# A change to a kernel

A Trainium2 kernel in raw Bass. Each change is traced through the code before it is run; then its result is given, and at the end why.

## The inputs

From the reference program:

~~~python
kernel_name = 'mk_gps_d2_gnn_r16_cf0e25'
~~~

The reference program's inputs, by name, type and shape:

~~~text
x: float32 [3125, 256]
src: int32 [100000]
dst: int32 [100000]
edge_weight: float32 [100000]
L0_gnn_eps: float32 [1]
L0_gnn_W1: float32 [256, 512]
L0_gnn_b1: float32 [512]
L0_gnn_W2: float32 [512, 256]
L0_gnn_b2: float32 [256]
L0_gnn_gamma: float32 [256]
L0_gnn_beta: float32 [256]
L0_mix_t: float32 [4]
L0_mix_w_qkv: float32 [256, 384]
L0_mix_mem_kv: float32 [2, 4, 32, 4]
L0_mix_w_out: float32 [128, 256]
L0_mix_b_out: float32 [256]
L0_mix_g_out: float32 [256]
L0_mix_g_pre: float32 [256]
L0_ffn_Wg: float32 [8, 256]
L0_ffn_bg: float32 [8]
L0_ffn_W1: float32 [8, 1024, 256]
L0_ffn_b1: float32 [8, 1024]
L0_ffn_W2: float32 [8, 256, 1024]
L0_ffn_b2: float32 [8, 256]
L1_gnn_W1: float32 [256, 256]
L1_gnn_b1: float32 [256]
L1_gnn_W2: float32 [256, 256]
L1_gnn_b2: float32 [256]
L1_mix_w_qkv: float32 [1536, 256]
L1_mix_w_out: float32 [256, 512]
L1_mix_b_out: float32 [256]
L1_ffn_Wr: float32 [256, 8]
L1_ffn_W1s: float32 [256, 1024]
L1_ffn_b1s: float32 [1024]
L1_ffn_W2s: float32 [1024, 256]
L1_ffn_b2s: float32 [256]
L1_ffn_W1p: float32 [8, 256, 1024]
L1_ffn_b1p: float32 [8, 1024]
L1_ffn_W2p: float32 [8, 1024, 256]
L1_ffn_b2p: float32 [8, 256]
~~~

## The kernel

This version passes the check below. Parts that the changes do not touch are left out, as marked.

~~~python
from contextlib import ExitStack
import concourse.bass as bass
from concourse import mybir
F32 = mybir.dt.float32
I32 = mybir.dt.int32
BF16 = mybir.dt.bfloat16
F32R = mybir.dt.float32r
ALU = mybir.AluOpType
ACT = mybir.ActivationFunctionType
AX = mybir.AxisListType.X
AXY = mybir.AxisListType.XY
N = 3125
D = 256
T = 25
G = 7
# ... lines 16 to 22 left out
WG = 13
FIRSTS = 784
WN = WG * 128
# ... lines 26 to 57 left out
def program(nc, ctx, a, out):
    at, sems = {}, {}
    def S(name):
        if name not in sems:
            sems[name] = ctx.enter_context(nc.semaphore(name))
        return sems[name]
# ... lines 64 to 88 left out
    CB = sb("CB", [128, 128 * 4 + 8 + 1 + 32 + WG + 128 + T + 2])
# ... lines 90 to 92 left out
    w2h = CB[:, 553:553 + WG]
    iota = CB[:, 553 + WG:681 + WG]
    number = CB[:, 681 + WG:681 + WG + T]
    none = [CB[:, 681 + WG + T + q:682 + WG + T + q] for q in range(2)]
# ... lines 97 to 133 left out
    firstf = r1_all[:, 2640:3424]
    below = h_all[:, 0:WG * 392].bitcast(BF16).rearrange("p (g n) -> p g n", g=WG)
    rowi = r1_all[:, 0:WN].bitcast(I32).rearrange("p (g n) -> p g n", g=WG)
    rowf = DR[:, 0:WN].rearrange("p (g n) -> p g n", g=WG)
    edges = h_all[:, 0:3 * WN].rearrange("p (g n k) -> p g n k", g=WG, k=3)
    edges_i = h_all[:, 0:3 * WN].bitcast(I32).rearrange("p (g n k) -> p g n k", g=WG, k=3)
    edst, esrc = edges_i[:, :, :, 0], edges_i[:, :, :, 1]
    wrel, wlo, eew = edges[:, :, :, 0], edges[:, :, :, 1], edges[:, :, :, 2]
    wok, whii = (t.rearrange("p (g n) -> p g n", g=WG) for t in (r1_all[:, 0:WN], wide_wb[:, 8540:8540 + WN]))
    wkey = wok
    wprod = [wide_wb[:, i:i + 128] for i in range(2944, 2944 + 2 * WN, 128)]
    pick = small[:, 0:92]
    cnt4, row4, beg4 = (pick[:, i * WG:(i + 1) * WG] for i in range(3))
    row4i, beg4i = (pick[:, i * WG:(i + 1) * WG].bitcast(I32) for i in (3, 4))
    inside, goodc, middle = pick[:, 65:66], pick[:, 66:67], pick[:, 67:68]
    ALL_INSIDE = float(2 * EDGES - 128 * WN)
    deg2 = small[:, 970:970 + 2 * WG].rearrange("p (g r) -> p g r", r=2)
    def keys(t, o):
        return t[:, o:o + WINDOWS].bitcast(BF16).rearrange("p (w two) -> p w two", two=2)
    lo2, key2 = keys(DR, 1600), keys(DR, 0)
    PARTS = 3
    parts2 = [t[:, o:o + PARTS * n].bitcast(BF16).rearrange("p (w k two) -> p w k two", k=PARTS, two=2)
              for t, o, n in ((WB, 6400, 512), (r1_all, 2528, 512), (r1_all, 0, 512), (r1_all, 1536, WINDOWS - 1536))]
    left = [WB[:, 6400 + WINDOWS:6400 + WINDOWS + 512], h_all[:, 3 * WN:3 * WN + 512],
            WB[:, 6400 + WINDOWS:6400 + WINDOWS + 512], r1_all[:, 1853:2365]]
    iota16 = r1_all[:, 1764:1828].bitcast(BF16)
    slot16 = r1_all[:, 1828:1853].bitcast(BF16)
    zero = wa[:, :]
    def loads_act(e):
        e.dma_start(CB[:, :], a["consts"]).then_inc(S("consts"), 16)
    def x_tiles_sp(e, t0, t1, name):
        e.dma_start(X[:, t0:t1, :], a["x"][t0 * 128:t1 * 128, :].rearrange("(t p) d -> p t d", p=128)).then_inc(S(name), 16)
    def early_sp(e):
        x_tiles_sp(e, 0, 4, "x_in0")
        e.dma_start(gw, a["m_wqkv"].rearrange("(c p) n -> p c n", p=128)).then_inc(S("w_in"), 16)
        e.dma_start(cols[:, 0:16], a["cols"]).then_inc(S("w_in"), 16)
        e.dma_start(memk, a["m_mk"]).then_inc(S("w_in"), 16)
        e.dma_start(memkT[:, :], a["m_mkT"]).then_inc(S("w_in"), 16)
        e.dma_start(memvT[:, 0:128], a["m_mvT"]).then_inc(S("w_in"), 16)
        e.dma_start(epsc, a["eps"].partition_broadcast(128)).then_inc(S("w_in"), 16)
        x_tiles_sp(e, 4, 8, "x_re")
        x_tiles_sp(e, 8, 12, "x_out1")
        e.dma_start(firsts, a["first"].partition_broadcast(128)).then_inc(S("first"), 16)
        x_tiles_sp(e, 12, 24, "x_in1")
        e.dma_start(wo0, a["m_wout"]).then_inc(S("x_in1"), 16)
        e.dma_start(bout0, a["m_bout"].partition_broadcast(128)).then_inc(S("x_in1"), 16)
        e.dma_start(gout0, a["m_gout"].partition_broadcast(128)).then_inc(S("x_in1"), 16)
        e.wait_ge(S("set"), 1)
        e.dma_start(X[0:LAST, T - 1, :], a["x"][(T - 1) * 128:N, :]).then_inc(S("x_in1"), 16)
    def late_sp(e):
        e.wait_ge(S("fill"), 16 * NF)
        e.dma_start(w1, a["g_w1"].rearrange("(c p) n -> p c n", p=128)).then_inc(S("w_late"), 16)
        e.dma_start(w2, a["g_w2"].rearrange("(c p) n -> p c n", p=128)).then_inc(S("w_late"), 16)
        e.dma_start(wg[0][:, :, :], a["f0_wg"].rearrange("p (c n) -> p c n", c=2)).then_inc(S("w_late"), 16)
        e.dma_start(wg[1][:, :, :], a["f1_wg"].rearrange("p (c n) -> p c n", c=2)).then_inc(S("w_late"), 16)
        e.dma_start(gc[0][:, :, :], a["c_w1"].rearrange("(c p) n -> p c n", p=128)).then_inc(S("w_late"), 16)
        e.dma_start(gc[1][:, :, :], a["c_w2"].rearrange("(c p) n -> p c n", p=128)).then_inc(S("w_late"), 16)
        e.dma_start(bout1, a["l_bout"].partition_broadcast(128)).then_inc(S("w_late"), 16)
        e.dma_start(bg, a["f0_bg"].partition_broadcast(128)).then_inc(S("w_late"), 16)
    PADS = [d[NP + 128 * q:NP + 128 * (q + 1), :] for d in (XD, Y, out) for q in range(2)]
    UNCOVERED = NP - 8 * OCTETS
    NF = len(PADS) + 1
    BACK = [0, 2, 4, 9, 17, T]
    def back_of(g):
        return slice(BACK[g], BACK[g + 1])
    def out_landed(i):
        return 16 * ((i % 4 == 0) + i // 4 + 1)
    def zero_sp(e):
        e.wait_ge(S("set"), 2)
        for view in PADS:
            e.dma_start(view, zero[:, 0:D]).then_inc(S("fill"), 16)
        e.dma_start(AW[:, 8 * OCTETS:NP].rearrange("(h p) d -> p h d", p=128),
                    zero[:, 0:T * UNCOVERED].rearrange("p (h d) -> p h d", d=UNCOVERED)).then_inc(S("fill"), 16)
    def sets_dve(e, c):
        e.memset(X[:, T - 1, :], 0.0).then_inc(S("set"), 1)
        e.memset(zero, 0.0).then_inc(S("set"), 1)
        e.memset(memvT[:, 128:129], 1.0).then_inc(S("set"), 1)
        e.memset(ones[:, :], 1.0).then_inc(S("set"), 1)
        c.add(e.memset(middle, -1.5))
        e.wait_ge(S("consts"), 16)
# ... lines 214 to 221 stand in the diff
        e.wait_ge(S("set"), 5)
    def counts_dve(e, c, gs):
        for g in gs:
            c.add(e.tensor_scalar(below[:, g, :], firstf, w2h[:, g:g + 1], None, ALU.is_lt, ALU.add, accum_out=cnt4[:, g:g + 1]))
    def windows_dve(e, c):
        c.wait()
        c.add(e.tensor_scalar(row4[:, 0:COUNTED], cnt4[:, 0:COUNTED], 1.0, 0.0, ALU.subtract, ALU.max))
        e.wait_ge(S("mix0_act"), M0A_KEXP)
        c.add(e.tensor_scalar(row4[:, COUNTED:WG], cnt4[:, COUNTED:WG], 0.5, FIRSTS / 2 - 1, ALU.mult, ALU.add))
        c.wait()
        c.add(e.tensor_scalar(row4[:, COUNTED:WG], row4[:, COUNTED:WG], 0.0, None, ALU.max))
        c.wait()
        e.tensor_copy(row4i, row4).then_inc(S("rows"), 1)
    def windows_act(e, gs):
        e.wait_ge(S("set"), 5)
        for g in gs:
            e.activation(below[:, g, :], firstf, ACT.Sign, scale=-1.0, bias=w2h[:, g:g + 1],
                         accum_out=cnt4[:, g:g + 1]).then_inc(S("mix0_act"), 1)
    def begins_dve(e, c):
        e.wait_ge(S("drow"), 16 * WG)
        for g in range(WG):
            c.add(e.tensor_scalar(rowf[:, g, :], rowi[:, g, :], w2h[:, g:g + 1], None, ALU.is_lt, ALU.add, accum_out=beg4[:, g:g + 1]))
        c.wait()
        c.add(e.scalar_tensor_tensor(beg4, row4, 128.0, beg4, ALU.mult, ALU.add))
        c.wait()
        e.tensor_copy(beg4i, beg4).then_inc(S("rows"), 1)
    def windows_pool(e):
        e.wait_ge(S("rows"), 1)
        for g in range(WG):
# ... lines 251 to 257 stand in the diff
    def weights_dve(e):
        for g in range(WG):
            for r in range(2):
                e.scalar_tensor_tensor(wprod[2 * g + r], wrel[:, g, :], r + 1.0, eew[:, g, :], ALU.is_equal, ALU.mult,
                                       accum_out=deg2[:, g, r:r + 1]).then_inc(S("fold"), 1)
    def degrees_pool(e):
        e.wait_ge(S("fold"), 2 * WG)
        e.wait_ge(S("good"), 1)
        e.tensor_scalar(deg2, deg2, goodc, None, ALU.mult).then_inc(S("degrees"), 1)
        e.wait_ge(S("degrees"), 1)
        e.dma_start(DEG.rearrange("(g p r) -> p g r", g=WG, r=2), deg2).then_inc(S("deg_out"), 16)
    def place_dve(e, g):
        return e.tensor_scalar(wrel[:, g, :], edst[:, g, :], w2h[:, g:g + 1], -0.5, ALU.subtract, ALU.subtract)
    def places_dve(e, c):
        e.wait_ge(S("edges"), 16 * WG)
        for g in range(WG - 1):
            c.add(place_dve(e, g))
        c.wait()
        place_dve(e, WG - 1).then_inc(S("mix0_dve"), 1)
    def places_act(e):
        e.wait_ge(S("mix0_dve"), M0V_REL + 1)
        e.activation(wok, wrel, ACT.Square, bias=middle).then_inc(S("mix0_act"), 1)
        e.wait_ge(S("mix0_act"), M0A_PLACES + 1)
        e.activation(sc_all[:, 0:WN], r1_all[:, 0:WN], ACT.Sign, scale=-1.0, bias=ones[:, 0:1],
                     accum_out=inside).then_inc(S("inside"), 1)
    def shift_dve(e, c):
        c.add(e.tensor_scalar(whii.bitcast(I32), esrc, 7, None, ALU.logical_shift_right))
    def places_in_tiles_dve(e, c):
        c.wait()
        e.scalar_tensor_tensor(wlo, whii.bitcast(I32), -128.0, esrc, ALU.mult, ALU.add).then_inc(S("wkey"), 1)
    def tiles_dve(e, c):
        e.wait_ge(S("wkey"), 1)
        c.add(e.scalar_tensor_tensor(whii, whii.bitcast(I32), 2.0, wrel, ALU.mult, ALU.add))
    def keys_dve(e, c):
        c.wait()
        e.wait_ge(S("inside"), 1)
        e.scalar_tensor_tensor(wkey, wok, 0.25, whii, ALU.is_le, ALU.mult).then_inc(S("wkey"), 1)
    FILLS = 4
    def windows_of(f):
        return slice(512 * f, min(512 * f + 512, WINDOWS))
    def twice(v):
        return v.unsqueeze(2).to_broadcast([128, v.shape[1], 2])
    def fill_of(f):
        o = windows_of(f)
        return B[4 + f][:, 0:o.stop - o.start]
    def part_of(f):
        o = windows_of(f)
        return B[6 + f % 2][:, 0:o.stop - o.start]
    def turn_keys_pe(e, v, f, bank):
        for g in range(4 * f, min(4 * f + 4, WG)):
            m = e.transpose(B[bank][:, (g - 4 * f) * 128:(g - 4 * f + 1) * 128], v[:, g, :], ident)
        return m
    def places_pe(e):
        e.wait_ge(S("wkey"), 1)
        for f in range(FILLS):
            turn_keys_pe(e, wlo, f, 4 + f).then_inc(S("keyT"), 1)
    def keys_pe(e, half):
        e.wait_ge(S("wkey"), 2)
        for f in (2 * half, 2 * half + 1):
            if half:
                e.wait_ge(S("key16"), f - 1)
            else:
                e.wait_ge(S("lo16"), FILLS)
            turn_keys_pe(e, wkey, f, 6 + f % 2).then_inc(S("keyT"), 1)
    def total_pe(e):
        e.wait_ge(S("set"), 4)
        e.wait_ge(S("inside"), 1)
        e.matmul(B[3][:, 0:1], ones[:, :], inside, start=True, stop=True).then_inc(S("total"), 1)
    def good_dve(e):
        e.wait_ge(S("total"), 1)
        e.tensor_scalar(goodc, B[3][:, 0:1], ALL_INSIDE, None, ALU.is_equal).then_inc(S("good"), 1)
        e.tensor_scalar(flagi[0:1, 0:1], B[3][0:1, 0:1], ALL_INSIDE, None, ALU.is_equal).then_inc(S("good"), 1)
    def keys_act(e):
        for f in range(FILLS):
            e.wait_ge(S("keyT"), f + 1)
            e.copy(lo2[:, windows_of(f), :], twice(fill_of(f))).then_inc(S("lo16"), 1)
    def keys16_act(e, half):
        e.wait_ge(S("good"), 1)
        for f in (2 * half, 2 * half + 1):
            e.wait_ge(S("keyT"), FILLS + f + 1)
            e.activation(key2[:, windows_of(f), :], twice(part_of(f)), ACT.Copy, scale=goodc).then_inc(S("key16"), 1)
    def turn_weights_pe(e, f):
        if f == 0:
            e.wait_ge(S("edges"), 16 * WG)
# ... lines 342 to 361 left out
        e.copy(parts2[f][:, :, 1, :], twice(rest_of(f))).then_inc(S("lo16"), 1)
    def second_rest_dve(e, f):
        e.wait_ge(S("lo16"), act_step(f, 1))
        e.tensor_tensor(rest_of(f), rest_of(f), parts2[f][:, :, 1, 0], ALU.subtract).then_inc(S("key16"), 1)
    def lows_act(e, f):
        e.wait_ge(S("key16"), dve_step(f, 1))
        e.copy(parts2[f][:, :, 2, :], twice(rest_of(f))).then_inc(S("lo16"), 1)
    st6 = small[:, 100:250].rearrange("p (t k) -> p t k", k=6)
    mv = small[:, 250:300].rearrange("p (t k) -> p t k", k=2)
    rstd = small[:, 300:325]
    nbias = small[:, 350:375]
    PAIRS = (T + 1) // 2
    def pair(p):
        return 2 * p, min(2, T - 2 * p)
    def add_pe(e, k, p, ready):
        t0, n = pair(p)
        ready(t0, n)
        if p >= 2:
            e.wait_ge(S("xadd"), PAIRS * (k // 2) + p - 1)
        for j in range(n):
            for c in range(2):
                t = e.transpose(B[4 + p % 2][:, j * D + c * 128:j * D + (c + 1) * 128],
                                (XT, H)[k // 2][:, c, (t0 + j) * 128:(t0 + j + 1) * 128], ident)
        t.then_inc(S("addT"), 1)
    def add_dve(e, k, p):
        t0, n = pair(p)
        e.wait_ge(S("addT"), PAIRS * (k // 2) + p + 1)
        e.tensor_tensor(X[:, t0:t0 + n, :], X[:, t0:t0 + n, :],
                        B[4 + p % 2][:, 0:n * D].rearrange("p (t d) -> p t d", d=D), ALU.add).then_inc(S("xadd"), 1)
        e.wait_ge(S("xadd"), PAIRS * (k // 2) + p + 1)
    def normed(k, g):
        return (2 * T + G) * k + 2 * (normed_tiles(k, g)[-1] + 1) + g + 1
    def statistics_dve(e, k, g, ready):
        ts = normed_tiles(k, g)
        n = normed(k, g) - 1 - 2 * len(ts)
        for t in ts:
            ready(t)
            e.bn_stats(st6[:, t, :], X[:, t, :]).then_inc(S("norm"), 1)
        for j, t in enumerate(ts):
            e.wait_ge(S("norm"), n + j + 1)
            e.bn_aggr(mv[:, t, :], st6[:, t, :]).then_inc(S("norm"), 1)
        e.wait_ge(S("norm"), n + 2 * len(ts))
    def norm_dve(e, k, ready, spare=None):
        for g in range(G):
            ts, i = normed_tiles(k, g), G * k + g + 1
            o = slice(ts[0], ts[-1] + 1)
            statistics_dve(e, k, g, ready)
            e.tensor_scalar(rstd[:, o], mv[:, o, 1], 1.0, 1e-5, ALU.mult, ALU.add).then_inc(S("var"), 1)
            e.wait_ge(S("std"), i)
            e.reciprocal(rstd[:, o], rstd[:, o]).then_inc(S("norm"), 1)
            e.wait_ge(S("norm"), normed(k, g))
            e.scalar_tensor_tensor(nbias[:, o], mv[:, o, 0], -1.0, rstd[:, o], ALU.mult, ALU.mult).then_inc(S("nb"), 1)
            if g:
                turn_dve(e, k, g - 1)
            if spare is not None:
                spare(g)
        turn_dve(e, k, G - 1)
    def norm_act(e, k, spare=None):
        for g in range(G):
            ts, i = normed_tiles(k, g), G * k + g + 1
            o = slice(ts[0], ts[-1] + 1)
            e.wait_ge(S("var"), i)
            e.sqrt(rstd[:, o], rstd[:, o]).then_inc(S("std"), 1)
            e.wait_ge(S("nb"), i)
            for t in ts:
                e.activation(XN[:, t, :], X[:, t, :], ACT.Identity, scale=rstd[:, t:t + 1],
                             bias=nbias[:, t:t + 1]).then_inc(S("xn"), 1)
            if g:
                turn_act(e, k, g - 1)
            if spare is not None:
                spare(g)
        turn_act(e, k, G - 1)
    def turn_pe(e, k, g):
        ts = normed_tiles(k, g)
        for c in range(2):
            bk = B[(2 * g + c) % 4]
            if g >= 2:
                e.wait_ge(S(f"xt{c}"), G * k + g - 1)
            for j, t in enumerate(ts):
                if c == 0:
# ... lines 442 to 448 stand in the diff
        e.copy(XT[:, 0, ts[0] * 128:(ts[-1] + 1) * 128], B[2 * g % 4][:, 0:len(ts) * 128]).then_inc(S("xt0"), 1)
        if g in BOTH.get(k, ()):
            e.wait_ge(S("xT"), 2 * (G * k + g) + 2)
            e.copy(XT[:, 1, ts[0] * 128:(ts[-1] + 1) * 128], B[(2 * g + 1) % 4][:, 0:len(ts) * 128]).then_inc(S("xt1"), 1)
    def turn_dve(e, k, g):
        if g in BOTH.get(k, ()):
            return
        ts = normed_tiles(k, g)
        e.wait_ge(S("xT"), 2 * (G * k + g) + 2)
        e.tensor_copy(XT[:, 1, ts[0] * 128:(ts[-1] + 1) * 128], B[(2 * g + 1) % 4][:, 0:len(ts) * 128]).then_inc(S("xt1"), 1)
    def scores_pe(e, k, g):
        e.wait_ge(S("xt0"), G * k + g + 1)
        e.wait_ge(S("xt1"), G * k + g + 1)
        for t in normed_tiles(k, g):
            for c in range(2):
                m = e.matmul(B[7][:, t * 8:t * 8 + 128].rearrange("p (r k) -> p r k", k=8), XT[:, c, t * 128:(t + 1) * 128],
                             wg[k // 2][:, c, :].unsqueeze(1).to_broadcast([128, 16, 8]),
                             start=(c == 0), stop=(c == 1), skip_group_check=True)
        if g == G - 1:
            m.then_inc(S("score"), 1)
    def warm_pe(e, bank, n):
        for _ in range(n):
            e.matmul(B[bank][:, 0:128], ident, tri, start=True, stop=True)
    def norm_pe(e, k, ready=None):
        for g in range(G):
            if ready is not None:
                for p in range(2 * g, min(2 * g + 2, PAIRS)):
                    add_pe(e, k, p, ready)
            if g:
                turn_pe(e, k, g - 1)
            if ready is None:
                warm_pe(e, 7, 6)
            if ready is not None and g >= 2:
                scores_pe(e, k, g - 2)
        turn_pe(e, k, G - 1)
        if ready is not None:
            scores_pe(e, k, G - 2)
            scores_pe(e, k, G - 1)
    def x_added(e, k):
        def ready(t):
            if t == 0 and k == 1:
                e.wait_ge(S("x_re"), 96)
            if t % 2 == 0:
                add_dve(e, k, t // 2)
        return ready
    def x_back(e):
        def ready(t):
            if t in BACK:
                e.wait_ge(S(f"sp{BACK.index(t)}"), 16)
        return ready
    class Group:
        def __init__(self, wide, base, space, n):
            self.wide, self.base, self.space, self.n = wide, base, space, n
        def rows_of_blocks(self, k):
            o = self.base + k * self.space
            return self.wide[:, o:o + (128 + k) * self.n].rearrange("p (t c) -> p t c", c=128 + k)
        def q(self):
            return self.rows_of_blocks(0)
        def k(self, n):
            return self.rows_of_blocks(1)[:, 0:n, 0:128]
        def one(self):
            return self.rows_of_blocks(2)[:, :, 128:129]
        def tile(self, i, k):
            o = self.base + k * self.space + (128 + k) * i
            return self.wide[:, o:o + 128 + (k == 2)]
        def qkv(self, i):
            o, s = self.base + 128 * i, self.space + i
            return self.wide[:, o:o + 3 * s].rearrange("p (k c) -> p k c", c=s)[:, :, 0:128]
    wide_r1 = nc.alloc_sbuf_tensor_at("wide_r1", [128, 4096], F32, offset=at["R1"])
    sections = [Group(wide_wb, 0, 2838, 22), Group(wide_r1, 2048, 388, 3)]
    QT = [sections[t // 22].tile(t % 22, 0) for t in range(T)]
    KT = [sections[t // 22].tile(t % 22, 1) for t in range(T)]
    VT = [sections[t // 22].tile(t % 22, 2) for t in range(T)]
    groups = [(sections[0].q()[:, 0:11, :], sections[0].k(22)[:, 0:11, :], 0, 11),
              (sections[0].q()[:, 11:22, :], sections[0].k(22)[:, 11:22, :], 11, 11),
              (sections[1].q(), sections[1].k(3), 22, 3)]
    q_all, k_all = sections[0].q(), sections[0].k(22)
    stretches = [(q_all[:, a0:a0 + n, :], k_all[:, a0:a0 + n, :], a0, n) for a0, n in ((0, 11), (11, 6), (17, 5))] + groups[2:]
    SUBTRACTED = (1, 3, 4)
    sd = small[:, 300:350].rearrange("p (k t) -> p k t", k=2)
    rs = small[:, 832:857]
    grow = small[:, 325:350]
    qm, qd = small[:, 375:475], small[:, 475:575]
    km, kb, kmore = small[:, 575:703], small[:, 704:832], small[:, 100:228]
    k2 = small[:, 904:906]
    s2, r2 = small[:, 906:931], small[:, 931:956]
    cwo = yob[1][:, 0, :]
    qt = [SC[:, i, :] for i in range(2)]
    junk = [yob[0][:, 0, :], yob[0][:, 1, :], yob[1][:, 1, :], SC[:, 2, 0:D]]
    LENGTHS = {2: slice(0, 12), 4: slice(12, 20), 6: slice(20, T)}
    M0P_KMAX, M0P_KALL, M0P_CTX, M0P_MASKED, M0P_CWO = range(5)
    M0A_KEXP, M0A_MEM, M0A_PLACES = WG - COUNTED, WG - COUNTED + 4, WG - COUNTED + 5
    M0V_W, M0V_RS, M0V_GROW, M0V_KMAX, M0V_DIAG, M0V_KSUB, M0V_MEM, M0V_REL, M0V_MASKED, M0V_CTX, M0V_CWO = (
        0, 2, 5, 6, 7, 8, 12, 13, 14, 15, 16)
    HEAD_SCALE = 32 ** -0.5
    def rows_of(t):
        return 128 if t < T - 1 else LAST
    def full_of(t0, n):
        return n if t0 + n < T else n - 1
    def qk_bank(t):
        return B[4 + t % 4]
    def out_bank(t):
        return B[2 + 2 * (t // 4 % 2) + t % 4 // 2]
    def out_of(t):
        return out_bank(t)[:, t % 2 * D:(t % 2 + 1) * D]
    def tiles_evacuated(g):
        return range(4 * (g - 2), T if g == G - 1 else 4 * (g - 1)) if g >= 2 else range(0)
    def first_norm_dve(e, c):
        for g in range(G):
            ts, i = tiles_of(g), g + 1
            o = slice(ts[0], ts[-1] + 1)
            if g == 0:
                e.wait_ge(S("x_in0"), 16)
                e.wait_ge(S("set"), 4)
            if g == 1:
                e.wait_ge(S("x_re"), 16)
            if g == 2:
                e.wait_ge(S("x_out1"), 16)
            if g == 3:
                e.wait_ge(S("x_in1"), 80)
            statistics_dve(e, 0, g, lambda t: None)
# ... lines 570 to 575 stand in the diff
                    e.tensor_scalar(gw[:, k, :], gw[:, k, :], gprec[:, k:k + 1], None, ALU.mult).then_inc(S("mix0_dve"), 1)
            e.wait_ge(S("std"), i)
            e.reciprocal(rstd[:, o], rstd[:, o]).then_inc(S("norm"), 1)
            e.wait_ge(S("norm"), normed(0, g))
# ... lines 580 to 597 stand in the diff
    def lengths_dve(e, c, o):
        c.add(e.tensor_scalar(rs[:, o], sd[:, 1, o], 1e-30, None, ALU.max))
        c.wait()
        c.add(e.reciprocal(rs[:, o], rs[:, o]))
        c.wait()
        c.add(e.tensor_tensor(rs[:, o], rs[:, o], mv[:, o, 1], ALU.mult))
        c.wait()
        c.add(e.tensor_tensor(rs[:, o], rs[:, o], sd[:, 1, o], ALU.add))
        c.wait()
        c.add(e.tensor_tensor(rs[:, o], rs[:, o], rstd[:, o], ALU.mult))
        c.wait()
        c.add(e.tensor_scalar(rs[:, o], rs[:, o], 0.5, 1e-12 / 16, ALU.mult, ALU.max))
        c.wait()
        e.reciprocal(rs[:, o], rs[:, o]).then_inc(S("mix0_dve"), 1)
    def first_norm_act(e):
        for g in range(G):
            ts, i = tiles_of(g), g + 1
# ... lines 615 to 632 stand in the diff
        e.activation(sections[t // 22].qkv(t % 22), qk_bank(t)[:, 0:384].rearrange("p (k c) -> p k c", k=3), ACT.Copy,
                     scale=rs[:, t:t + 1]).then_inc(S("qkv"), 1)
    def first_norm_pe(e):
        turn_pe(e, 0, 0)
        first_products_pe(e, 0)
        turn_pe(e, 0, 1)
        for g in range(2, G):
            turn_pe(e, 0, g)
            first_products_pe(e, g - 1)
        first_products_pe(e, G - 1)
    def first_products_pe(e, g):
        if g == 0:
            e.wait_ge(S("mix0_dve"), M0V_W + 2)
        e.wait_ge(S("xt0"), g + 1)
        e.wait_ge(S("xt1"), g + 1)
        for t in tiles_of(g):
            if t >= 4:
                e.wait_ge(S("qkv"), t - 3)
            e.matmul(qk_bank(t)[:, 0:384], XT[:, 0, t * 128:(t + 1) * 128], gw[:, 0, :], start=True, stop=False)
            e.matmul(qk_bank(t)[:, 0:384], XT[:, 1, t * 128:(t + 1) * 128], gw[:, 1, :], start=False, stop=True).then_inc(S("qk"), 1)
    def mix0_pe(e):
        e.wait_ge(S("mix0_dve"), M0V_KMAX + 1)
        e.transpose(B[0][:, 0:128], km, ident).then_inc(S("mix0_pe"), 1)
        e.wait_ge(S("mix0_dve"), M0V_DIAG + 1)
        e.matmul(B[1][:, 0:128], ones[:, :], km, start=True, stop=True).then_inc(S("mix0_pe"), 1)
        warm_pe(e, 2, 24)
        e.wait_ge(S("mix0_act"), M0A_MEM + 1)
        e.wait_ge(S("mix0_act"), M0A_KEXP + 4)
        e.matmul(B[2][:, 0:129], memkT[:, :], memvT[:, :], start=True, stop=False)
        for t in range(T):
            r = rows_of(t)
            m = e.matmul(B[2][:, 0:129], KT[t][0:r, 0:128], VT[t][0:r, 0:129], start=False, stop=(t == T - 1))
        m.then_inc(S("mix0_pe"), 1)
        e.wait_ge(S("mix0_dve"), M0V_MASKED + 1)
        e.transpose(B[0][:, 0:128], km, ident).then_inc(S("mix0_pe"), 1)
        e.wait_ge(S("mix0_dve"), M0V_CTX + 1)
        e.matmul(B[1][:, 0:D], kb, wo0, start=True, stop=True).then_inc(S("mix0_pe"), 1)
        places_pe(e)
        total_pe(e)
        for j in range(G + 1):
            if j < G:
                e.wait_ge(S("qn"), tiles_of(j)[-1] // 11 + 1)
                if j == 1:
                    e.wait_ge(S("mix0_dve"), M0V_CWO + 1)
                if j >= 2:
                    e.wait_ge(S("qt"), j - 1)
                for k, t in enumerate(tiles_of(j)):
                    m = e.transpose(B[j % 2][:, k * 128:(k + 1) * 128], QT[t], ident)
                m.then_inc(S("qT"), 1)
            if j:
                outs_pe(e, j - 1)
            if j in (1, 2):
                keys_pe(e, j - 1)
            if j in TURNED:
                turn_weights_pe(e, TURNED.index(j))
    TURNED = (2, 3, 5, 6)
    def outs_pe(e, j):
        e.wait_ge(S("qt"), j + 1)
        if j == 1:
            e.wait_ge(S("lo16"), 2)
        for k, t in enumerate(tiles_of(j)):
            if t % 2 == 0 and t >= 8:
                e.wait_ge(S("xmix"), t // 2 - 3)
            e.matmul(out_of(t), qt[j % 2][:, k * 128:(k + 1) * 128], cwo, start=(k % 2 == 0), stop=True,
                     skip_group_check=True).then_inc(S("ot"), 1)
    def q_exp_act(e, i):
        q = groups[i][0]
        e.wait_ge(S("qsub"), SUBTRACTED[i])
        e.activation(q, q, ACT.Exp).then_inc(S("qexp"), 1)
    def x_sum_act(e, tiles):
        for t in tiles:
            e.activation(X[:, t, :], X[:, t, :], ACT.Identity, scale=grow[:, t:t + 1], bias=nbias[:, t:t + 1]).then_inc(S("xsum"), 1)
    def mix0_act(e):
        e.wait_ge(S("mix0_dve"), M0V_GROW + 1)
        q_exp_act(e, 0)
        q_exp_act(e, 1)
        x_sum_act(e, range(0, 8))
        q_exp_act(e, 2)
        for i, (_, k, t0, n) in enumerate(groups):
            e.wait_ge(S("mix0_dve"), M0V_KSUB + i + 1)
# ... lines 713 to 747 left out
    def q_sub_dve(e, c, i):
        q, _, t0, n = stretches[i]
        gq = q.rearrange("p t (h d) -> p t h d", d=32)
        m4 = qm[:, t0 * 4:(t0 + n) * 4].rearrange("p (t h) -> p t h", h=4)
        e.wait_ge(S("qkv"), t0 + n)
        c.add(e.tensor_reduce(m4, gq, AX, ALU.max))
        c.wait()
        e.tensor_tensor(gq, gq, m4.unsqueeze(3).to_broadcast([128, n, 4, 32]), ALU.subtract).then_inc(S("qsub"), 1)
# ... lines 756 to 767 left out
        to = kmore if i else km
# ... lines 769 to 774 left out
    def mix0_dve(e, c):
        for i in (1, 2):
            q_sub_dve(e, c, i)
# ... lines 778 to 789 left out
        q_sub_dve(e, c, 3)
# ... lines 791 to 959 left out
    def sums_dve(e, b):
        n = columns_of(b)
        to = XT[:, :, 128 * b:128 * b + n]
        if b == 0:
            e.wait_ge(S("gate"), 1)
            e.wait_ge(S("qk"), T)
# ... lines 966 to 1032 left out
    def count_act(e):
        highs_act(e, 2)
        for b in range(T + 6):
            for i in range(8):
                if has_batch(b, i):
                    hots_act(e, 8 * b + i)
                if b == 0 and 1 <= i < 6:
                    if i == 1:
                        e.wait_ge(S("fold"), 2 * WG)
# ... lines 1042 to 1095 left out
    def count_pool(e):
# ... lines 1097 to 1101 left out
        with e.Else():
            e.wait_ge(S("xd_out"), 80)
            e.wait_ge(S("qk"), T)
# ... lines 1105 to 1870 left out
    def split_act(e, g):
        e.wait_ge(S("xt0"), 2 * G + g + 1)
        e.wait_ge(S("xt1"), 2 * G + g + 1)
# ... lines 1874 to 1948 left out
    def mix1_pe(e):
        e.wait_ge(S("xt0"), 3 * G)
        e.wait_ge(S("xt1"), 3 * G)
# ... lines 1952 to 2167 left out
    def last_add_pe(e, g):
        ts = normed_tiles(3, g)
        e.wait_ge(S("conv"), 2 * PB + 2 * (g + 1))
        if g:
            e.wait_ge(S("xadd"), PAIRS + g)
            e.wait_ge(S("xt1"), G * 3 + g)
# ... lines 2174 to 2188 left out
    def last_scores_pe(e, g):
        e.wait_ge(S("xt0"), G * 3 + g + 1)
        e.wait_ge(S("xt1"), G * 3 + g + 1)
# ... lines 2192 to 2236 left out
    def last_turn_dve(e, g):
        ts = normed_tiles(3, g)
        e.wait_ge(S("xT"), 2 * (G * 3 + g) + 2)
        e.tensor_copy(XT[:, 1, ts[0] * 128:(ts[-1] + 1) * 128], B[turn_banks(g)[1]][:, 0:len(ts) * 128]).then_inc(S("xt1"), 1)
# ... lines 2241 to 2289 left out
    def sp_program(e):
        early_sp(e)
        e.wait_ge(S("qk"), T)
        e.wait_ge(S("edges"), 16 * WG)
# ... lines 2294 to 2455 left out
def _layout(i):
# ... lines 2457 to 2470 left out
    window = np.arange(WG)[None, :] * 128 + k[:, None]
# ... lines 2472 to 2516 left out
~~~

## The check

Each version is built for the chip and then run in the instruction-level simulator with its race detector on. The run must end, and the outputs must be finite and agree with the reference within bounds. A version can fail by a data race, a semaphore race, a deadlock, NaN or inf, wrong values, a read of memory that it has not written, or a refusal by the build. The simulator fills memory that was never written with NaN and refuses most reads of bytes that still belong to an earlier tile.

## Change 1, to the kernel above

~~~diff
--- before.py
+++ after.py
@@ -214,8 +214,8 @@
         c.add(e.tensor_copy(iota16, iota))
         c.add(e.tensor_scalar(slot16, iota[:, 0:2 * T], 1.0, None, ALU.add))
     COUNTED = 7
-    COUNTS_DVE = {1: range(0, 2), 2: range(2, 4), 3: range(4, 6), 4: range(6, COUNTED)}
-    COUNTS_ACT = {1: range(COUNTED, 10), 2: range(10, 12), 3: range(12, WG)}
+    COUNTS_DVE = {1: (range(0, 0), range(0, 2)), 2: (range(2, 5), range(5, COUNTED))}
+    COUNTS_ACT = {1: (range(0, 0), range(COUNTED, 10)), 2: (range(10, 12), range(12, WG))}
     def firsts_dve(e):
         e.wait_ge(S("first"), 16)
         e.tensor_copy(firstf, firsts).then_inc(S("set"), 1)
@@ -251,7 +251,6 @@
             e.indirect_dma_start(rowi[:, g, :], None, a["dst"].rearrange("(r k) -> r k", k=128),
                                  bass.IndirectOffsetOnAxis(ap=row4i[:, g:g + 1], axis=0)).then_inc(S("drow"), 16)
         e.wait_ge(S("rows"), 2)
-        e.wait_ge(S("qk"), T)
         for g in range(WG):
             e.indirect_dma_start(h_all[:, 384 * g:384 * (g + 1)].bitcast(I32), None, a["edges"].rearrange("(r k) -> r k", k=3),
                                  bass.IndirectOffsetOnAxis(ap=beg4i[:, g:g + 1], axis=0)).then_inc(S("edges"), 16)
@@ -442,7 +441,7 @@
                     e.wait_ge(S("xn"), T * k + t + 1)
                 m = e.transpose(bk[:, j * 128:(j + 1) * 128], XN[:, t, c * 128:(c + 1) * 128], ident)
             m.then_inc(S("xT"), 1)
-    BOTH = {1: (3, 4, 5, 6)}
+    BOTH = {0: (6,), 1: (3, 4, 5, 6)}
     def turn_act(e, k, g):
         ts = normed_tiles(k, g)
         e.wait_ge(S("xT"), 2 * (G * k + g) + 1)
@@ -570,6 +569,8 @@
             c.add(e.tensor_scalar(sd[:, 1, o], mv[:, o, 1], 1.0, None, ALU.mult))
             c.wait()
             e.tensor_scalar(sd[:, 0, o], mv[:, o, 1], 1.0, 1e-5, ALU.mult, ALU.add).then_inc(S("var"), 1)
+            if g == G - 1:
+                q_sub_dve(e, c, 0)
             if g == 0:
                 e.wait_ge(S("w_in"), W_IN)
                 for k in range(2):
@@ -580,18 +581,18 @@
             e.scalar_tensor_tensor(nbias[:, o], mv[:, o, 0], -1.0, rstd[:, o], ALU.mult, ALU.mult).then_inc(S("nb"), 1)
             if g in LENGTHS:
                 lengths_dve(e, c, LENGTHS[g])
+            if g in COUNTS_DVE:
+                counts_dve(e, c, COUNTS_DVE[g][0])
             if g:
                 turn_dve(e, 0, g - 1)
             if g == 1:
                 firsts_dve(e)
             if g in COUNTS_DVE:
-                counts_dve(e, c, COUNTS_DVE[g])
-            if g == 4:
+                counts_dve(e, c, COUNTS_DVE[g][1])
+            if g == 2:
                 windows_dve(e, c)
-        q_sub_dve(e, c, 0)
+        begins_dve(e, c)
         k_max_dve(e, c, 0)
-        turn_dve(e, 0, G - 1)
-        begins_dve(e, c)
         e.tensor_scalar(grow, rstd, 1.0, None, ALU.add).then_inc(S("mix0_dve"), 1)
         for section in sections:
             c.add(e.memset(section.one(), 1.0))
@@ -615,18 +616,22 @@
             o = slice(ts[0], ts[-1] + 1)
             e.wait_ge(S("var"), i)
             e.sqrt(sd[:, :, o], sd[:, :, o]).then_inc(S("std"), 1)
+            if g == 1:
+                turn_act(e, 0, 0)
             e.wait_ge(S("nb"), i)
             for t in ts:
                 e.activation(XN[:, t, :], X[:, t, :], ACT.Identity, scale=rstd[:, t:t + 1],
                              bias=nbias[:, t:t + 1]).then_inc(S("xn"), 1)
-            if g:
+            if g in COUNTS_ACT:
+                windows_act(e, COUNTS_ACT[g][0])
+            if g >= 2:
                 turn_act(e, 0, g - 1)
             for t in tiles_evacuated(g):
                 if t == 4 * (G - 2):
                     turn_act(e, 0, G - 1)
                 first_products_act(e, t)
             if g in COUNTS_ACT:
-                windows_act(e, COUNTS_ACT[g])
+                windows_act(e, COUNTS_ACT[g][1])
     def first_products_act(e, t):
         e.wait_ge(S("mix0_dve"), M0V_RS + (t >= 12) + (t >= 20) + 1)
         e.wait_ge(S("qk"), t + 1)
~~~

### Trace

1. The hunks in the diff's order.
 - `COUNTS_DVE`/`COUNTS_ACT`: the 13 counts are redistributed into pairs at g=1 and g=2. Touches `below` (`h_all`), `firstf` (`r1_all`), `cnt4`, `mix0_act`.
 - `windows_pool`: `e.wait_ge(S("qk"), T)` is removed before the edge gathers into `h_all`.
 - `BOTH`: gains `0: (6,)`. Touches `XT[:, 1, ...]`, bank 1 and `xt1` in the first norm.
 - `first_norm_dve`: `q_sub_dve(e, c, 0)` moves to after the `var` increment of g=6. Touches `qkv`, `qm`, `qsub`.
 - Same function: counts split around `turn_dve`, `windows_dve` at g=2, `begins_dve` directly after the loop, `turn_dve(e, 0, G - 1)` removed.
 - `first_norm_act`: `turn_act(e, 0, 0)` moves ahead of the `nb` wait of g=1; counts are split around `turn_act`.

2. Are all counts still made? DVE: 0–1, 2–4, 5–6, giving 7 = `COUNTED`. ACT: 7–9, 10–11, 12, giving 6 = `M0A_KEXP`. On DVE, `firsts_dve` runs at g=1 after the empty first range and before `range(0, 2)`. ACT waits for `set` 5. `windows_dve` begins with `c.wait()` and waits for `mix0_act` 6, so every `cnt4` column is written before it is read. The totals close.

3. Can `windows_dve` at g=2 deadlock? The sixth ACT count (g=12) comes after `first_products_act` of tiles 0–3. Those need `mix0_dve` at 3: two weight scalings at g=0 plus the first `lengths_dve`, which DVE does earlier in g=2. They also need `qk` 1..4, from `first_products_pe(0)`, which needs `xt0` 1 and `xt1` 1. These come from `turn_act(0,0)`, in ACT's g=1, and `turn_dve(0,0)`, in DVE's g=1. `turn_act(0,1)` needs `xT` 3, from `turn_pe(0,1)` after the XN tiles of group 1. Nothing there waits on `rows`. It closes.

4. Does the early `turn_act(0,0)` wait on something later? It needs `xT` 1, from `turn_pe(0,0)`, which needs the `xn` increments of group 0, done in ACT's g=0. It closes.

5. Can the early `q_sub_dve(0)` block DVE? It waits for `qkv` 11. With `range(4 * (g - 2), 4 * (g - 1))`, tiles 8–11 are evacuated in ACT's g=4. This needs `lengths_dve` of g=2, `nb` 5, and `first_products_pe(2)`, which needs `xt0` 3 and `xt1` 3 (DVE's g=3) and `qkv` up to 8 (ACT's g=3). DVE has passed all of its part by g=6, and the `var` increment precedes the wait, so ACT is not held either. `qkv` is incremented by ACT in tile order, so 11 covers tiles 0–10. It closes.

6. What did the removed `qk` wait guard? The gathers cover `h_all` columns 0 to 384·13 = 4992. `below` covers 0 to 392·13 = 5096, and it is written during the first norm with no wait for `qk` T, so live product operands in that span would already clash. The earlier owners are the `below` writes: ACT's are covered by `mix0_act` 6 ahead of `rows` 1, and DVE's by the `c.wait()` before it. Pool waits for `rows` 2. On the printed lines this closes.

7. `begins_dve` now precedes any DVE wait for the group-6 transposes, and writes `rowf` in `DR`. The allocations of `DR` and `XN` are left out, so whether they share bytes cannot be decided. `rowi` in `r1_all` 0–1664 lies below section 1, which starts at 2048. The reads of `firstf` (2640–3424) end at g=2, before tiles 22–24 are evacuated there. DVE waits only on Pool's gathers at `drow`, and Pool needs only `rows` 1. No failure is shown.

8. Group 6 of the first norm: `turn_act(0, 6)` now waits for `xT` 13, copies half 0, waits for `xT` 14, copies `B[13 % 4]` = bank 1 into `XT[:, 1, ...]` for tile 24 and increments `xt1`. Bank 1 was last read for group 4 (9 % 4 = 1), and `turn_pe(0,6)` waits for `xt1` 5, which covers that. Group 5 sits in bank 3. No bank conflict.

9. Who increments `xt1`, and in what order? DVE makes groups 0–5; ACT now makes group 6. `first_products_pe(5)` waits `e.wait_ge(S("xt1"), g + 1)`, i.e. 6, meaning group 5's copy by DVE. Can ACT's group-6 increment supply the sixth count instead?
 - DVE's g=6: `nb` is incremented to 7, then `lengths_dve` of tiles 20–24 (seven dependent operations), then `turn_dve(e, 0, 5)`, which makes the sixth increment.
 - ACT's g=6: after `nb` 7, XN of tile 24, `turn_act(0, 5)`, products of tiles 16–19, then at t=20 `turn_act(0, 6)`.
 - Tiles 16–19 need `mix0_dve` at `M0V_RS` + 2 = 4, met by the lengths of g=4, and `qk` up to 20, from `first_products_pe(4)`, which needs `xt1` 5 only.
 - PE then runs `turn_pe(0, 6)`, waiting for `xt1` ≥ 5, `xt0` ≥ 5 and `xn` 25. This gives `xT` 14 without group 5's DVE copy.
 So no wait orders DVE's `xt1` of group 5 before ACT's `xt1` of group 6. The Trainium skill's architecture page says that engines run in parallel and synchronize only through semaphores. With five DVE increments plus ACT's one, PE passes the wait for 6 and may read `XT[:, 1, 20*128:24*128]` before DVE writes it.

10. Does `norm_act` with `BOTH[1]` have the same hole? There the first ACT copy, `turn_act(1,3)`, runs in ACT's g=4 after the `nb` of g=4, which DVE issues after `turn_dve(1,2)` in its g=3. Here the handover from DVE to ACT happens at groups 5 and 6, and the last `nb` precedes `turn_dve(0,5)`. The difference is real. In the old code DVE alone incremented `xt1` in this norm, so the wait for 6 was exact.

11. Weighing. No deadlock was found, and the counts agree. The unordered pair of `xt1` increments exists on every schedule: the wait for 6 can be met by either engine's increment. The data race on `XT[:, 1, ...]` is its consequence, and depends on ACT overtaking the DVE length operations. The semaphore fault ranks first; the undecidable overlap in step 7 ranks below. The forecast is a semaphore race on `xt1` at the products of group 5.

Verdict before the run: it fails with a semaphore race (chance of passing: 8 in 100).

### Result

The version failed with a semaphore race.

~~~text
SemaphoreRace: Activation (I-4333) increments semaphore 167:xt1 from 6 to 7 and is not ordered after PE (I-19727)'s wait for it >= 6, which can be met by DVE (I-13162) (incremented it to 6) and also by this update: on hardware the wait may pass after either.
~~~

## Trying a fix

Step 9 found this fault: DVE I-13162 raises `xt1` to 6 for group 5, Activation I-4333 raises it to 7 for group 6, and PE I-19727 waits for 6. A repair must put the Activation increment after DVE's; `turn_act` is where the counter changes hands.

~~~diff
--- before.py
+++ after.py
@@ -448,4 +448,5 @@
         e.copy(XT[:, 0, ts[0] * 128:(ts[-1] + 1) * 128], B[2 * g % 4][:, 0:len(ts) * 128]).then_inc(S("xt0"), 1)
         if g in BOTH.get(k, ()):
+            e.wait_ge(S("xt1"), G * k + g)
             e.wait_ge(S("xT"), 2 * (G * k + g) + 2)
             e.copy(XT[:, 1, ts[0] * 128:(ts[-1] + 1) * 128], B[(2 * g + 1) % 4][:, 0:len(ts) * 128]).then_inc(S("xt1"), 1)
~~~

The seventh increment now follows the six that PE's wait counts. DVE reaches group 5's copy after `qkv` 11, `std` 7 and `xT` 12, none of which needs the new wait, so no cycle appears. In norm 1 the waits are for 10 to 13, already supplied by DVE's groups and Activation's earlier ones. The main risk is an overlap in left-out allocations, exposed by the earlier gathers or by the `begins_dve` move. Chance of passing: 80 in 100.

The patched version passed the check.

The pass confirms that ordering Activation's seventh `xt1` increment after the sixth cures the fault; the patched version was not run on a chip. The try says that a repair must put the Activation increment after DVE's, which is too strong: leaving group 6's copy on DVE, as the passing kernel does, would also remove the fault. The patch gives up one overlap: in the first norm, Activation's copy of group 6's second half now waits for DVE's copy of group 5. The products of tiles 20 to 24, which Activation evacuates after that, were meant to follow DVE's copy already, since `first_products_pe(5)` waits for `xt1` 6. The norm 1 waits were not tested alone. The printed lines show no other place to mend.

## Why change 1 failed

The rule comes from the message: a wait must not be one that either of two unordered increments can meet. The passing kernel was protected because DVE alone incremented `xt1` in the first norm.

A chip would be exposed too (not run): the Trainium skill's architecture page says that engines synchronize only through semaphores, so PE could read `XT[:, 1, ...]` for group 5 before DVE writes it.

The trace in hindsight. The forecast was right, by the right cause. Step 9 decided it and holds, `xT` 14 and the seven operations in `lengths_dve` included. Step 10's contrast holds: `turn_act(1,3)` follows an `nb` that DVE issues after `turn_dve(1,2)`. Step 6 leans on left-out allocations, and step 7 left the overlap of `DR` and `XN` undecided; the patched version keeps both places unchanged, so the simulator's check found no fault there, which settles nothing about the chip. The stale read of `XT` was not separately reported.

To carry over. When part of a sequence of increments on one semaphore moves to another engine, look for waits that count only the old engine's increments. Ordering the new engine's first increment after such a wait, or after the increments that the wait counts, keeps the new engine's increment from helping to meet that wait.
